# A change to a kernel

A Trainium2 kernel in Tile. Each change is traced through the code before it is run; then its result is given, and at the end why.

## The inputs

From the reference program:

~~~python
kernel_name = 'mk_xattn_ffn_d2_seqx_r8_87b434'
~~~

The reference program's inputs, by name, type and shape:

~~~text
x: float32 [32, 64, 512]
ctx_4096: float32 [32, 64, 512]
L0_xattn_Wq: float32 [512, 4096]
L0_xattn_bq: float32 [4096]
L0_xattn_Wkv: float32 [512, 2048]
L0_xattn_bkv: float32 [2048]
L0_xattn_Wo: float32 [4096, 512]
L0_xattn_bo: float32 [512]
L0_ffn_gate_w: float32 [512, 8]
L0_ffn_up_w: float32 [512, 1024]
L0_ffn_down_w: float32 [1024, 512]
L0_ffn_fc1_w: float32 [512, 256]
L0_ffn_fc2_w: float32 [256, 512]
L0_ffn_expert_w: float32 [256, 256]
L0_ffn_ln_gamma: float32 [512]
L0_ffn_ln_beta: float32 [512]
L1_xattn_wq: float32 [512, 512]
L1_xattn_wk: float32 [128, 512]
L1_xattn_wv: float32 [128, 512]
L1_xattn_wo: float32 [512, 512]
L1_xattn_ln_w: float32 [512]
L1_ffn_W_gate: float32 [512, 8]
L1_ffn_b_gate: float32 [8]
L1_ffn_W_e: float32 [8, 512, 512]
L1_ffn_b_e: float32 [8, 512]
~~~

## The kernel

This version passes the check below. Parts that the changes do not touch are left out, as marked.

~~~python
import math
from contextlib import ExitStack
import concourse.bass as bass
import concourse.tile as tile
from concourse import mybir
from concourse.masks import make_identity
from concourse._compat import with_exitstack
F32 = mybir.dt.float32
I32 = mybir.dt.int32
AF = mybir.ActivationFunctionType
ALU = mybir.AluOpType
AX = mybir.AxisListType
PSUM = bass.MemoryType.PSUM
P = 128
T = 2048
HID = 512
KT = HID // P
CH = 512
NC = T // CH
TT = CH // P
NG = 8
NE = 8
EPS = 1e-5
@with_exitstack
def layers(ctx: ExitStack, tc: tile.TileContext, a: dict, out: bass.AP):
    nc = tc.nc
    nc.scalar.preload_act_table_set("natural_log_exp_and_others")
    const = ctx.enter_context(tc.tile_pool(name="const", bufs=1))
    xpool = ctx.enter_context(tc.tile_pool(name="xres", bufs=1))
    small = ctx.enter_context(tc.tile_pool(name="small", bufs=4))
    banks = ExitStack()
    pools = {"psum": banks.enter_context(tc.tile_pool(name="psum", bufs=2, space=PSUM))}
    dram = ctx.enter_context(tc.tile_pool(name="dram", bufs=1, space=bass.MemoryType.DRAM))
    room = ExitStack()
    pools["work"] = room.enter_context(tc.tile_pool(name="work0", bufs=2))
    bufs = {"t8": 2, "t4": 2, "t2": 4}
    arena = xpool.tile([P, NE, KT, HID], F32, tag="arena", name="arena")
    cells = arena.rearrange("p e k n -> p (e k n)")
    def quarters(at, n):
        return cells[:, at : at + n * 512].rearrange("p (i k n) -> p i k n", k=2, n=256)
# ... lines 41 to 53 left out
    def t8(name):
        return pools["work"].tile([P, 4, 512], F32, tag="t8", name=name, bufs=bufs["t8"])
    def t4(name):
        return pools["work"].tile([P, 2, 512], F32, tag="t4", name=name, bufs=bufs["t4"])
    def t2(name):
        return pools["work"].tile([P, 512], F32, tag="t2", name=name, bufs=bufs["t2"])
    def ps_mm(name):
        return pools["psum"].tile(
            [P, 512], F32, tag="mm", name=name, bufs=pools.get("mm", 4)
        )
    def ps_sc(name):
        return pools["psum"].tile([P, 512], F32, tag="sc", name=name, bufs=2)
    def ps_sc2(name):
        return pools["psum"].tile([P, 2, 512], F32, tag="sc2", name=name, bufs=2)
    def ps_tr(name):
        return pools["psum"].tile([P, 512], F32, tag="tr", name=name, bufs=2)
    def accumulate(ps, pairs):
        for i, (lhsT, rhs) in enumerate(pairs):
            nc.tensor.matmul(ps, lhsT, rhs, start=(i == 0), stop=(i == len(pairs) - 1))
    def pin(ins):
        return tc.keep_in_program_order(ins)
    def accumulate_next(ps, pairs):
        for i, (lhsT, rhs) in enumerate(pairs):
            pin(
                nc.tensor.matmul(ps, lhsT, rhs, start=(i == 0), stop=(i == len(pairs) - 1))
            )
    weights = xpool.tile([P, 2, 5120], F32, tag="weights", name="weights")
    def rows(ap):
        return ap.rearrange("(k p) n -> p k n", p=P)
    def part(w, at, k, n):
        return w[:, at : at + k * n].rearrange("p (k n) -> p k n", k=k)
    def load_queries0(g, slot):
        wq = part(weights[:, slot], 0, KT, 512)
        nc.sync.dma_start(wq, rows(a["Wq"][:, g * 512 : (g + 1) * 512]))
        return wq
    def load_out0(g, slot):
        wo = part(weights[:, slot], 3072, 4, HID)
        nc.sync.dma_start(wo, rows(a["Wo"][g * 512 : (g + 1) * 512, :]))
        return wo
    def load_attn0(g, slot):
        return load_queries0(g, slot), load_out0(g, slot)
    def load_kv(g, value):
        w = part(weights[:, value], 2048, KT, 2 * P)
        at = (value * NG + g) * P
        nc.sync.dma_start(w, rows(a["Wkv"][:, at : at + 2 * P]))
        return w
    def load_up():
        w = weights[:, 0]
        up, latent = part(w, 0, KT, 1024), part(w, 4096, KT, 256)
        nc.sync.dma_start(up, rows(a["up_w"]))
        return up, latent
    def fold_latent(dst):
        fc1 = t4("fc1").rearrange("p a (b n) -> p (a b) n", n=256)
        nc.sync.dma_start(fc1, rows(a["fc1_w"]))
# ... lines 108 to 124 left out
    def load_down():
        w = weights[:, 1]
        down, fc2 = part(w, 0, 8, HID), part(w, 4096, 2, HID)
        nc.sync.dma_start(down, rows(a["down_w"]))
        nc.sync.dma_start(fc2, rows(a["fc2_w"]))
        return down, fc2
    def load_attn1():
        w = weights.rearrange("p i n -> p (i n)")
        kT = [w[:, i : i + CH] for i in (0, 512, 1024, 5632)]
        vb = [part(w, i, 8, P) for i in (1536, 2560, 3584, 4608)]
        wq, wo = part(w, 6144, KT, HID), part(w, 8192, 4, HID)
        wkv = t4("w_kv")
        wk, wv = (wkv[:, i, :].rearrange("p (k n) -> p k n", k=KT) for i in range(2))
        nc.sync.dma_start(wk, rows(a["wk1"]))
        nc.sync.dma_start(wv, rows(a["wv1"]))
        nc.sync.dma_start(wq, rows(a["wq1"]))
        nc.sync.dma_start(wo, rows(a["wo1"]))
        return wq, wk, wv, wo, kT, vb
    def load_experts(es):
        for e in es:
            nc.sync.dma_start(arena[:, e], rows(a["W_e"][e]))
    X = xpool.tile([P, NC * TT, HID], F32, tag="x", name="x")
    xs = [X[:, i, :] for i in range(NC * TT)]
    def load_ctx(c, dst):
        src = rows(a["ctxT"][:, c * CH : (c + 1) * CH])
        if len(dst.shape) == 4:
            for j in range(2):
                for i in range(2):
                    nc.sync.dma_start(
                        dst[:, 2 * j + i], src[:, 2 * j : 2 * j + 2, i * 256 : (i + 1) * 256]
                    )
        else:
            nc.sync.dma_start(dst, src)
# ... lines 158 to 168 left out
    def constant(name, shape, src):
        t = const.tile(shape, F32, tag=name, name=name)
        nc.gpsimd.dma_start(t, src)
        return t
    def gate_columns(name, src):
        t = const.tile([P, KT, 32], F32, tag=name, name=name)
        nc.gpsimd.memset(t, 0.0)
        nc.gpsimd.dma_start(t[:, :, 0:NE], rows(src))
        return t
    ident = const.tile([P, P], F32, tag="ident", name="ident")
    make_identity(nc, ident)
    bq = constant("bq", [P, 32], a["bqT"])
    bkv = constant("bkv", [P, 16], a["bkvT"])
    bo = constant("bo", [P, HID], a["bo"].broadcast_to([P, HID]))
    gate0 = gate_columns("gate0", a["gate_w"])
    ln_w = constant("ln_w", [P, KT], a["ln_wT"])
    gate1 = gate_columns("gate1", a["W_gate"])
    b_gate = constant("b_gate", [P, NE], a["b_gate"].broadcast_to([P, NE]))
    head_mask = const.tile([P, NG], F32, tag="head_mask", name="head_mask")
    nc.gpsimd.memset(head_mask, 1.0)
    nc.gpsimd.affine_select(
        out=head_mask, in_=head_mask, compare_op=ALU.is_ge, fill=0.0,
        base=0, pattern=[[-16, NG]], channel_multiplier=1,
    )
    nc.gpsimd.affine_select(
        out=head_mask, in_=head_mask, compare_op=ALU.is_ge, fill=0.0,
        base=15, pattern=[[16, NG]], channel_multiplier=-1,
    )
    odd_mask = const.tile([P, 2], F32, tag="odd_mask", name="odd_mask")
    nc.vector.tensor_reduce(
        odd_mask, head_mask.rearrange("p (i r) -> p r i", r=2), AX.X, ALU.add
    )
    pair_mask = const.tile([P, 32], F32, tag="pair_mask", name="pair_mask")
# ... lines 202 to 204 left out
    earlier = const.tile([P, NE, NE], F32, tag="earlier", name="earlier")
    nc.gpsimd.memset(earlier, 1.0)
    nc.gpsimd.affine_select(
        out=earlier, in_=earlier, compare_op=ALU.is_gt, fill=0.0,
        base=0, pattern=[[1, NE], [-1, NE]], channel_multiplier=0,
    )
    before = const.tile([P, P], F32, tag="before", name="before")
    nc.gpsimd.memset(before, 1.0)
    nc.gpsimd.affine_select(
        out=before, in_=before, compare_op=ALU.is_gt, fill=0.0,
        base=0, pattern=[[1, P]], channel_multiplier=-1,
    )
    ones = const.tile([P, P], F32, tag="ones", name="ones")
    nc.gpsimd.memset(ones, 1.0)
    steps = const.tile([P, 64], F32, tag="steps", name="steps")
    nc.gpsimd.iota(
        steps, pattern=[[1, 64]], base=0, channel_multiplier=0,
        allow_small_or_imprecise_dtypes=True,
    )
    FIRST = (NC - 1) * CH
    FULL = -(-(2 * FIRST - NE * (P - 1)) // P)
    COVER = (2 * FIRST + NE * (P - 1)) // P
    NB = (2 * T + NE * (P - 1)) // P
    xg = dram.tile([NE * T, HID], F32, name="xg")
    yg = dram.tile([NB * P, HID], F32, name="yg")
    start_row = const.tile([P, NE], F32, tag="start_row", name="start_row")
    nc.gpsimd.iota(
        start_row, pattern=[[T, NE]], base=0, channel_multiplier=0,
        allow_small_or_imprecise_dtypes=True,
    )
    zero = const.tile([P, P], F32, tag="zero", name="zero")
# ... lines 236 to 238 left out
    def clear_list(e):
        ins = nc.sync.dma_start(
            xg[e * T : (e + 1) * T, :].rearrange("(p m) (k n) -> p (m k) n", p=P, n=P),
            zero[:, None, :].broadcast_to([P, T // P * KT, P]),
        )
        clearings.append(ins.ins)
# ... lines 245 to 258 left out
    def gate_sums(parts, ps, name):
        for t in range(TT):
            s = slice(t * P, (t + 1) * P)
            pin(nc.tensor.transpose(ps[:, s], parts[:, s], ident))
        logits = small.tile([P, TT, NE], F32, tag="lg", name=f"lgs_{name}")
        pin(
            nc.vector.tensor_reduce(
                logits, ps.rearrange("p (t k e) -> p t e k", t=TT, k=KT)[:, :, 0:NE, :],
                AX.X, ALU.add,
            )
        )
        return logits
    def inv_sqrt(v, name):
        y = small.tile(v.shape, F32, tag="rsqrt", name=f"rs_{name}")
        nc.vector.tensor_scalar(
            y.bitcast(I32), v.bitcast(I32), -0.5, float(0x5F3759DF), ALU.mult, ALU.add
        )
        half = small.tile(v.shape, F32, tag="half", name=f"hf_{name}")
        nc.vector.tensor_scalar(half, v, -0.5, None, ALU.mult)
        u = small.tile(v.shape, F32, tag="newton", name=f"nw_{name}")
        for _ in range(3):
# ... lines 280 to 283 left out
    def first_inv_sqrt(v, name):
        y = small.tile(v.shape, F32, tag="rsqrt", name=f"rs_{name}")
        nc.scalar.activation(y, v, AF.Ln)
        nc.scalar.activation(y, y, AF.Exp, scale=-0.5)
        half = small.tile(v.shape, F32, tag="half", name=f"hf_{name}")
        nc.vector.tensor_scalar(half, v, -0.5, None, ALU.mult)
        u = small.tile(v.shape, F32, tag="newton", name=f"nw_{name}")
        nc.vector.tensor_tensor(u, y, y, ALU.mult)
        nc.vector.tensor_tensor(u, u, half, ALU.mult)
        nc.vector.scalar_tensor_tensor(y, u, 1.5, y, ALU.add, ALU.mult)
        return y
    def row_stats(tiles, name, rms=False, root=inv_sqrt, pinned=False):
        mv = small.tile([P, len(tiles), 2], F32, tag="mv", name=f"mv_{name}")
        for t, x in enumerate(tiles):
            st = small.tile([P, 6], F32, tag="bnst", name=f"st_{name}_{t}")
# ... lines 299 to 302 left out
        v = small.tile([P, len(tiles)], F32, tag="var", name=f"v_{name}")
# ... lines 304 to 310 left out
    def softmax(dst, ps, scale, name):
        d3 = dst.rearrange("p (g m) -> p g m", g=8)
        p3 = ps.rearrange("p (g m) -> p g m", g=8)
        mx = small.tile([P, 8], F32, tag="mx", name=f"mx_{name}")
        nc.vector.tensor_reduce(mx, p3, AX.X, ALU.max)
        nc.vector.tensor_tensor(d3, p3, mx[:, :, None].broadcast_to([P, 8, 64]), ALU.subtract)
        nc.scalar.activation(dst, dst, AF.Exp, scale=scale)
        sm = small.tile([P, 8], F32, tag="sm", name=f"sm_{name}")
        nc.vector.tensor_reduce(sm, d3, AX.X, ALU.add)
        rs = small.tile([P, 8], F32, tag="rs", name=f"rs_{name}")
        nc.vector.reciprocal(rs, sm)
        nc.vector.tensor_tensor(d3, d3, rs[:, :, None].broadcast_to([P, 8, 64]), ALU.mult)
    def chunk_stats(c, name, **how):
        return row_stats(xs[c * TT : (c + 1) * TT], name, **how)
    def q_heads(qT, h):
        v = qT.rearrange("p a (b n) -> p (a b) n", n=P)
        return v[:, (h // 2) * 8 : (h // 2) * 8 + 8, (h % 2) * 64 : (h % 2) * 64 + 64]
    def q_pair(qT, p, b):
        return qT.rearrange("p a (b n) -> p (a b) n", n=P)[:, p * 8 + b, :]
    def add_to_x(i, ps):
        nc.vector.tensor_tensor(xs[i], ps, xs[i], ALU.add)
    def left_sums(engine, a11, a12, a21, a22, sums):
        s1, s2, s4 = sums if isinstance(sums, list) else (sums[:, i] for i in range(3))
        engine.tensor_tensor(s1, a21, a22, ALU.add)
        engine.tensor_tensor(s2, s1, a11, ALU.subtract)
        engine.tensor_tensor(a21, a11, a21, ALU.subtract)
        engine.tensor_tensor(s4, a12, s2, ALU.subtract)
        return {"11": a11, "12": a12, "22": a22, "1": s1, "2": s2, "3": a21, "4": s4}
    def right_sums(engine, b11, b12, b21, b22, sums, t3=None):
        t1, t2, t4 = (sums[:, i] for i in range(3))
        t3 = b12 if t3 is None else t3
        engine.tensor_tensor(t1, b12, b11, ALU.subtract)
        engine.tensor_tensor(t2, b22, t1, ALU.subtract)
        engine.tensor_tensor(t3, b22, b12, ALU.subtract)
        engine.tensor_tensor(t4, b21, t2, ALU.subtract)
        return {"11": b11, "21": b21, "22": b22, "1": t1, "2": t2, "3": t3, "4": t4}
# ... lines 347 to 359 left out
    def w_quarters(w):
        return [w[:, 2 * i : 2 * i + 2, j * 256 : (j + 1) * 256] for i in range(2) for j in range(2)]
    class InOrder:
        def __init__(self, engine):
            self.engine = engine
        def tensor_tensor(self, *operands):
            pin(self.engine.tensor_tensor(*operands))
    adder = [InOrder(nc.gpsimd)]
    def add_bias(c):
        for x in xs[c * TT : (c + 1) * TT]:
            adder[0].tensor_tensor(x, x, bo, ALU.add)
# ... lines 371 to 398 left out
    def attn0_right(hx, engine):
        return right_sums(engine, hx[:, 0], hx[:, 1], hx[:, 2], hx[:, 3], hx[:, 4:7])
    kv_room = pools["work"].tile([P, 2, 2048], F32, tag="kv_room", name="kv_room", bufs=1)
# ... lines 402 to 409 left out
    kv_tiles = pools["work"].tile([P, 5, 512], F32, tag="kv", name="kv", bufs=1)
    kv_free, kv = list(range(5)), {}
    def kv_left(w, value):
        k11, k12, k21, k22 = (
            w[:, 2 * j : 2 * j + 2, i * P : (i + 1) * P] for i in range(2) for j in range(2)
        )
        return left_sums(adder[0], k11, k12, k21, k22, kv_sums[value])
    def ctx_right(c):
        x = ctx_q[c % 2]
        return right_sums(adder[0], x[:, 0], x[:, 1], x[:, 2], x[:, 3], ctx_sums[c % 2])
# ... lines 420 to 424 left out
        dst = [kv_tiles[:, kv[value, g + i, c], :] for i in range(2)]
# ... lines 426 to 440 left out
        def keep(ps, i, at):
            u = kept[at // 2][:, at % 2 * 256 : at % 2 * 256 + 256]
            if value:
                nc.scalar.copy(u, ps[:, 0:256])
            else:
                nc.scalar.activation(
                    u, ps[:, 0:256], AF.Identity, bias=bkv[:, g + i : g + i + 1]
                )
            return u
        def close(i, half, ps, u):
            ordered.tensor_tensor(
                dst[i][:, half * 256 : half * 256 + 256], ps[:, 0:256], u, ALU.add
            )
# ... lines 454 to 488 left out
    def kv_use(value, g, c):
        at = kv.pop((value, g, c))
        kv_free.append(at)
        return kv_tiles[:, at, :]
# ... lines 493 to 498 left out
        def with_bias(ps, heads, name):
            u = t2(f"{name}_{n}")
            for m in range(2):
                nc.scalar.activation(
                    u[:, m * 256 : (m + 1) * 256], ps[:, m * 256 : (m + 1) * 256], AF.Identity,
                    bias=bq[:, 4 * g + 2 * heads + m : 4 * g + 2 * heads + m + 1],
                )
            return u
        def close(heads, half, ps, u):
            pin(
                nc.vector.tensor_tensor(
                    q5[:, heads, :, 4 * half : 4 * half + 4, :],
                    ps.rearrange("p (m b q) -> p m b q", m=2, q=64),
                    u.rearrange("p (m b q) -> p m b q", m=2, q=64),
                    ALU.add,
                )
            )
# ... lines 516 to 540 left out
    def attn0_scores(g, c, qT):
        n = f"a{g}_{c}"
        kT = kv_use(0, g, c)
        at = t4(f"at_{n}")
        for p in range(2):
            sc = ps_sc(f"sc_{n}_{p}")
            for b in range(8):
                s = slice(b * 64, (b + 1) * 64)
                accumulate_next(sc[:, s], [(q_pair(qT, p, b), kT[:, s])])
            softmax(at[:, p, :], sc, 1.0 / math.sqrt(128), f"{n}_{p}")
        return at
    def attn0_turn(g, c, at):
        n = f"o{g}_{c}"
        atT = t4(f"atT_{n}").rearrange("p a (b q) -> p (a b) q", q=2 * P)
        atT = atT.rearrange("p t (i q) -> p t i q", i=2)
        for p in range(2):
            pt = ps_mm(f"pt_{n}_{p}").rearrange("p (t n) -> p t n", t=TT)
            for t in range(TT):
                pin(
                    nc.tensor.transpose(pt[:, t, :], at[:, p, t * P : (t + 1) * P], ident)
                )
            nc.scalar.copy(atT[:, :, p, :], pt)
        return atT
# ... lines 564 to 585 left out
        def add(tokens, half, ps):
            i = c * TT + 2 * tokens
            dst = X[:, i : i + 2, half * 256 : (half + 1) * 256]
            nc.vector.tensor_tensor(dst, ps.rearrange("p (m n) -> p m n", m=2), dst, ALU.add)
# ... lines 590 to 615 left out
    def open_visit(v):
        w = w_next
        k11, k12, k21, k22 = w_quarters(w[0])
        visits[v] = {"w": w, "q": left_sums(adder[0], k11, k21, k12, k22, wq_sums)}
    def kv_chunk(p, j):
        return 2 * (2 * p // NG) + j, 2 * p % NG
    def make_kv(value, p, j):
        c, g = kv_chunk(p, j)
        attn0_kv(value, g, c, kv_lefts[value], ctx_rights[c])
# ... lines 625 to 634 left out
    NP = NC // 2 * NG // 2
# ... lines 636 to 649 left out
        for _ in range(3):
            next(q, None)
        for _ in range(2):
# ... lines 653 to 660 left out
        for _ in range(3):
# ... lines 662 to 717 left out
    pools["work"] = ctx.enter_context(tc.tile_pool(name="work", bufs=2))
# ... lines 719 to 746 left out
    def ffn_route(c, parts):
        n = f"f{c}"
        logits = gate_sums(parts, ps_sc(f"lg_{n}"), n)
        top = small.tile([P, TT, NE], F32, tag="top", name=f"top_{n}")
        for t in range(TT):
            nc.vector.max(top[:, t, :], logits[:, t, :])
        rw = small.tile([P, TT], F32, tag="rw", name=f"rw_{n}")
        nc.vector.tensor_tensor(rw, top[:, :, 0], top[:, :, 1], ALU.add)
        return rw
# ... lines 756 to 768 left out
    def ffn_up(c, right):
        hs = [t8(f"hs_f{c}_{j}").rearrange("p i (k n) -> p i k n", k=2) for j in range(2)]
        def half(j):
            n, left = f"f{c}_{j}", ups[j]
            def keep(ps, name):
                u = t2(f"{name}_{n}")
                nc.scalar.copy(u, ps)
                return u
            def close(block, ps, u):
                h = hs[j][:, block].rearrange("p k n -> p (k n)")
                nc.vector.tensor_tensor(h, ps, u, ALU.add)
                nc.scalar.activation(h, h, AF.Relu)
                nc.gpsimd.tensor_tensor(h, h, h, ALU.mult)
# ... lines 782 to 807 left out
        for _ in range(7):
# ... lines 809 to 821 left out
        def both(left, right):
            return [(lefts[j][left], downs[j][right]) for j in range(2)]
        def add(tokens, half, ps):
            dst = s8[:, 2 * tokens : 2 * tokens + 2, half * 256 : (half + 1) * 256]
            nc.vector.tensor_tensor(dst, ps.rearrange("p (m n) -> p m n", m=2), dst, ALU.add)
# ... lines 827 to 873 left out
    pools["psum"] = banks.enter_context(tc.tile_pool(name="psum1", bufs=2, space=PSUM))
# ... lines 875 to 903 left out
    def norm_row(c, t, stats, h, i=None):
        mv, rstd = stats
        i = t if i is None else i
        pin(
            nc.vector.tensor_scalar(
                h, xs[c * TT + t], mv[:, i, 0:1], rstd[:, i : i + 1], ALU.subtract, ALU.mult
            )
        )
    def turn_row(t, h, res, name):
        pt = ps_tr(f"pt_{name}_{t}").rearrange("p (k n) -> p k n", k=KT)
        for k in range(KT):
            pin(
                nc.tensor.transpose(pt[:, k, :], h[:, k * P : (k + 1) * P], ident)
            )
        nc.scalar.copy(res[:, :, t * P : (t + 1) * P], pt)
    def attn1_mask(c, b):
        i = (c * 8 + b) % 4
        kb = key_slots[:, i * P : (i + 1) * P]
        pin(
            nc.gpsimd.tensor_tensor(
                kb.rearrange("p (r m) -> p r m", r=2),
                kT1[c][:, None, b * 64 : (b + 1) * 64].broadcast_to([P, 2, 64]),
                odd_mask[:, :, None].broadcast_to([P, 2, 64]),
                ALU.mult,
            )
        )
        return kb
    def attn1_scores(c, b, qT, kb):
# ... lines 932 to 940 left out
        for u in range(2):
            s4 = sc[u][:, :, 0:256].rearrange("p i (g m) -> p i g m", m=64)
            a4 = at[:, 2 * u : 2 * u + 2, :].rearrange("p i (g m) -> p i g m", m=64)
            mx = small.tile([P, 2, 4], F32, tag="mx", name=f"mx_{n}_{u}")
# ... lines 945 to 994 left out
    def attn1_out(k, oT, halves):
        for i in halves:
            pp = shared.pop() if shared else ps_mm(f"pp_{k}_{i}")[:, 0:256]
            ss = slice(256 * i, 256 * i + 256)
            accumulate_next(pp, [(oT[:, j, :], wo1[:, j, ss]) for j in range(4)])
            x = xs[k][:, ss]
            nc.vector.tensor_tensor(x, pp, x, ALU.add)
    def attn1_queries(c, rT, qT, j, halves):
        for i in halves:
            pq = ps_mm(f"pq_b{c}_{j}_{i}")
            shared[:] = [pq[:, 256:512]]
            pq = pq[:, 0:256]
            ss = slice(256 * i, 256 * i + 256)
            accumulate_next(
                pq, [(wq1[:, k, j * P : (j + 1) * P], rT[:, k, ss]) for k in range(KT)]
            )
            nc.scalar.copy(
                q_heads(qT, j)[:, 4 * i : 4 * i + 4], pq.rearrange("p (b q) -> p b q", q=64)
            )
    counts, slots = [], {}
    def route_parts(c, fT):
        n = f"e{c}"
        return gate_parts(gate1, lambda k: fT[:, k, :], ps_tr(f"gp_{n}"), n)
    def route_keep(c, parts):
# ... lines 1019 to 1025 left out
        rank = small.tile([P, TT, NE], F32, tag="rank", name=f"rank_{n}", bufs=2)
# ... lines 1027 to 1029 left out
        tmp = t2(f"cmp_{n}").rearrange("p (i t e f) -> p i t e f", i=2, t=TT, e=NE)
# ... lines 1031 to 1040 left out
        keep = small.tile([P, TT, NE], F32, tag="keep", name=f"keep_{n}")
        pin(nc.vector.tensor_scalar(keep, rank, 1.5, None, ALU.is_lt))
        return keep
    def route_places(c, keep):
# ... lines 1045 to 1049 left out
        tot = small.tile([P, 2, TT, NE], F32, tag="tot", name=f"tot_{n}", bufs=2)
        pin(nc.vector.tensor_copy(tot, cnt[:, 0:64].rearrange("p (i t e) -> p i t e", i=2, t=TT)))
        run = small.tile([P, TT + 1, NE], F32, tag="run", name=f"run_{n}", bufs=2)
        if counts:
            pin(nc.vector.tensor_copy(run[:, 0, :], counts[-1]))
        else:
            pin(nc.vector.memset(run[:, 0, :], 0.0))
        for t in range(TT):
            pin(nc.vector.tensor_tensor(run[:, t + 1, :], run[:, t, :], tot[:, 1, t, :], ALU.add))
        counts.append(run[:, TT, :])
        pos = small.tile([P, TT, NE], F32, tag="pos", name=f"pos_{n}")
        pin(nc.vector.tensor_tensor(pos, tot[:, 0], run[:, 0:TT, :], ALU.add))
        slots[c] = (pos, keep)
        return chosen(pos, keep, start_row, n)
    scatters, full_loads = {c: [] for c in range(NC)}, []
    def route_row(c, h, at, t, r):
# ... lines 1066 to 1075 left out
        if c == NC - 1:
            for load in full_loads:
                tc.declare_no_dep(ins, load, reason="rows of full blocks are others")
        for clearing in clearings:
            tc.add_manual_dep(ins, clearing.name, waits, reason="cleared before")
        scatters[c].append(ins)
    def chosen(pos, keep, offset, name):
        q = small.tile([P, TT, NE], F32, tag="q", name=f"q_{name}", bufs=2)
        if len(offset.shape) == 2:
            offset = offset[:, None, :].broadcast_to([P, TT, NE])
        pin(nc.vector.tensor_tensor(q, pos, offset, ALU.add))
        pin(nc.vector.tensor_tensor(q, q, keep, ALU.mult))
        two = small.tile([P, 2, TT], F32, tag="two", name=f"two_{name}", bufs=2)
        pin(nc.vector.tensor_reduce(two[:, 1, :], q, AX.X, ALU.max))
        pin(nc.vector.tensor_reduce(two[:, 0, :], q, AX.X, ALU.add))
        pin(nc.vector.tensor_tensor(two[:, 0, :], two[:, 0, :], two[:, 1, :], ALU.subtract))
        at = small.tile([P, 2, TT], I32, tag=f"at_{name}", name=f"at_{name}", bufs=1)
        pin(nc.vector.tensor_copy(at, two))
        return at
    def whole_blocks(dst, count, op, name):
        cmp = t2(f"cmp_{name}")[:, 0 : NE * 16].rearrange("p (e t) -> p e t", e=NE)
        first = 1 if op == ALU.is_ge else 0
        scaled = small.tile([P, NE], F32, tag="scaled", name=f"sc_{name}", bufs=2)
        pin(nc.vector.tensor_scalar(scaled, count, 1.0 / P, None, ALU.mult))
        pin(
            nc.vector.tensor_tensor(
                cmp, scaled[:, :, None].broadcast_to([P, NE, 16]),
                steps[:, None, first : first + 16].broadcast_to([P, NE, 16]), op,
            )
        )
        pin(nc.vector.tensor_reduce(dst, cmp, AX.X, ALU.add))
    num = const.tile([P, 3, NE], F32, tag="num", name="num")
    slot = const.tile([P, 3, NE], F32, tag="slot", name="slot")
    block = const.tile([P, 3, NE], F32, tag="block", name="block")
    shift = const.tile([P, 3, NE], F32, tag="shift", name="shift")
    def lay_class(k, before, name):
        tmp = t2(f"lay_{name}")[:, 0 : NE * NE].rearrange("p (e f) -> p e f", e=NE)
        pin(
            nc.vector.tensor_tensor(
                tmp, num[:, k, None, :].broadcast_to([P, NE, NE]), earlier, ALU.mult
            )
        )
        pin(nc.vector.tensor_reduce(slot[:, k, :], tmp, AX.X, ALU.add))
        if before is not None:
            pin(nc.vector.tensor_scalar(slot[:, k, :], slot[:, k, :], before, None, ALU.add))
        pin(nc.vector.tensor_tensor(shift[:, k, :], slot[:, k, :], block[:, k, :], ALU.subtract))
        pin(nc.vector.tensor_scalar(shift[:, k, :], shift[:, k, :], float(P), None, ALU.mult))
    def class_slots(j0, j1, classes, name):
        nb, ns = j1 - j0, classes * NE - 1
        flat = [x[0:1].rearrange("p k e -> p (k e)") for x in (num, slot, block)]
        tmp = t4(f"own_{name}").rearrange("p a n -> p (a n)")
        own = tmp[0:1, 0 : nb * ns].rearrange("p (j s) -> p j s", s=ns)
        ends = small.tile([1, 3, 3 * NE], F32, tag="ends", name=f"ends_{name}", bufs=1)[:, :, 0:ns]
        pin(nc.vector.tensor_tensor(ends[:, 0], flat[1][:, 0:ns], flat[0][:, 0:ns], ALU.add))
        pin(nc.vector.memset(ends[:, 1], 1.0))
        for k in range(1, classes):
            pin(nc.vector.memset(ends[:, 1, k * NE - 1 : k * NE], 1.0 - NE))
        pin(
            nc.vector.tensor_tensor(
                ends[:, 2], flat[2][:, 1 : ns + 1], flat[2][:, 0:ns], ALU.subtract
            )
        )
        pin(nc.vector.tensor_tensor(ends[:, 2], ends[:, 2], flat[0][:, 0:ns], ALU.subtract))
        at = small.tile([1, 2, 24], F32, tag="blk", name=f"blk_{name}", bufs=1)[:, :, 0:nb]
        for i in range(2):
            pin(
                nc.vector.tensor_tensor(
                    own,
                    ends[:, 0, None, :].broadcast_to([1, nb, ns]),
                    steps[0:1, j0:j1, None].broadcast_to([1, nb, ns]),
                    ALU.is_le,
                )
            )
            pin(
                nc.vector.tensor_tensor(
                    own, own, ends[:, 1 + i, None, :].broadcast_to([1, nb, ns]), ALU.mult
                )
            )
            pin(nc.vector.tensor_reduce(at[:, i, :], own, AX.X, ALU.add))
        e, b = at[:, 0, :], at[:, 1, :]
        pin(nc.vector.tensor_tensor(b, b, steps[0:1, j0:j1], ALU.add))
        pin(nc.vector.tensor_scalar(b, b, float(T // P - 1), float(P), ALU.min, ALU.mult))
        pin(nc.vector.scalar_tensor_tensor(b, e, float(T), b, ALU.mult, ALU.add))
        bi = small.tile([1, 2, 24], I32, tag="bi", name=f"bi_{name}", bufs=2)[:, :, 0:nb]
        pin(nc.vector.tensor_copy(bi, at))
        return bi
    def close_full():
        pin(nc.vector.memset(block[:, 0, :], 0.0))
        whole_blocks(num[:, 0, :], counts[NC - 2], ALU.is_ge, "full")
        lay_class(0, None, "0")
        yield
        whole_blocks(block[:, 2, :], counts[NC - 2], ALU.is_gt, "cover")
        pin(nc.vector.tensor_copy(block[:, 1, :], num[:, 0, :]))
        pin(nc.vector.tensor_tensor(num[:, 1, :], block[:, 2, :], num[:, 0, :], ALU.subtract))
        yield
        yield class_slots(0, FULL, 1, "full")
    def close_rest():
        whole_blocks(num[:, 2, :], counts[NC - 1], ALU.is_gt, "all")
        pin(nc.vector.tensor_tensor(num[:, 2, :], num[:, 2, :], block[:, 2, :], ALU.subtract))
        total = small.tile([P, 2], F32, tag="total", name="total", bufs=1)
        pin(nc.vector.tensor_reduce(total[:, 0:1], num[:, 0, :], AX.X, ALU.add))
        pin(nc.vector.tensor_reduce(total[:, 1:2], block[:, 2, :], AX.X, ALU.add))
        lay_class(1, total[:, 0:1], "1")
        lay_class(2, total[:, 1:2], "2")
        return class_slots(FULL, NB, 3, "rest")
    def token_rows(c):
        pos, keep = slots[c]
        k = 0 if c < NC - 1 else 1
        n = f"r{c}"
        wide = [P, TT, NE]
        edge = small.tile([P, 2, NE], F32, tag="edge", name=f"edge_{n}", bufs=2)
        pin(nc.vector.tensor_scalar(edge[:, 0, :], block[:, k + 1, :], float(P), None, ALU.mult))
        pin(nc.vector.tensor_tensor(edge[:, 1, :], shift[:, k, :], shift[:, k + 1, :], ALU.subtract))
        off = small.tile([P, TT, NE], F32, tag="off", name=f"off_{n}", bufs=2)
        pin(nc.vector.tensor_tensor(off, pos, edge[:, 0, None, :].broadcast_to(wide), ALU.is_lt))
        pin(nc.vector.tensor_tensor(off, off, edge[:, 1, None, :].broadcast_to(wide), ALU.mult))
        pin(
            nc.vector.tensor_tensor(
                off, off, shift[:, k + 1, None, :].broadcast_to(wide), ALU.add
            )
        )
        return chosen(pos, keep, off, n)
    def load_rows(j0, j1):
        base = 0 if j0 < FULL else FULL
        xr = t8(f"xr_{j0}")
        for j in range(j0, j1):
            v = nc.values_load(
                tables[base][0:1, 1, j - base : j - base + 1], engines=[mybir.EngineType.SP],
                min_val=0, max_val=NE * T - P,
                skip_runtime_bounds_check_because="an expert's list and a block within it",
            )
            load = nc.sync.dma_start(xr[:, j - j0, :], xg[bass.ds(v, P), :]).ins
            for c in range(NC):
                for ins in scatters[c]:
                    if j < FULL and c == NC - 1:
                        tc.declare_no_dep(load, ins, reason="rows of full blocks are others")
                    else:
                        tc.add_manual_dep(load, ins.name, waits, reason="all rows are written")
            if j < FULL:
                full_loads.append(load)
        return xr
    def block_turn(j, xr):
        pt = ps_tr(f"px_{j}").rearrange("p (k n) -> p k n", k=KT)
        for k in range(KT):
            pin(nc.tensor.transpose(pt[:, k, :], xr[:, k * P : (k + 1) * P], ident))
        xT = t2(f"xT_{j}").rearrange("p (k n) -> p k n", k=KT)
        nc.scalar.copy(xT, pt)
        return xT
    def block_expert(j, xT):
        base = 0 if j < FULL else FULL
        v = [
            nc.values_load(
                tables[base][0:1, 0, j - base : j - base + 1], engines=[e],
                min_val=0, max_val=NE - 1,
                skip_runtime_bounds_check_because="a count of lists, less than NE",
            )
            for e in (mybir.EngineType.PE, mybir.EngineType.DVE)
        ]
        py = ps_mm(f"py_{j}")
# ... lines 1235 to 1237 left out
        )
        y = t2(f"y_{j}")
        pin(nc.vector.tensor_tensor(y, py, be1[:, bass.ds(v[1], 1), :], ALU.add))
        nc.scalar.activation(y, y, AF.Relu, scale=0.5)
        nc.scalar.dma_start(yg[j * P : (j + 1) * P, :], y)
    def gather(c, t, at, ys):
        slots_of = COVER if c < NC - 1 else NB
        for r in range(2):
            nc.gpsimd.indirect_dma_start(
                out=ys[:, r, :],
                out_offset=None,
                in_=yg[0 : slots_of * P, :],
                in_offset=bass.IndirectOffsetOnAxis(ap=at[:, r, t : t + 1], axis=0),
            )
    def combine(c, t, ys):
        x = xs[c * TT + t]
        pin(nc.vector.tensor_tensor(ys[:, 0, :], ys[:, 0, :], ys[:, 1, :], ALU.add))
        pin(nc.vector.tensor_tensor(x, x, ys[:, 0, :], ALU.add))
        nc.sync.dma_start(out[(c * TT + t) * P : (c * TT + t + 1) * P, :], x)
# ... lines 1257 to 1259 left out
    def rows_step(c, t0):
        n = f"b{c}"
        if t0 == 0:
            prep["rT", c] = t8(f"rT_{n}")
        prep["hb", c, t0] = [t2(f"h_{n}_{t}") for t in (t0, t0 + 1)]
        for i in range(2):
            norm_row(c, t0 + i, prep["stats", c], prep["hb", c, t0][i])
    def turn_step(c, t0):
        for i in range(2):
            turn_row(t0 + i, prep["hb", c, t0][i], prep["rT", c], f"b{c}")
    def route_step(c, step):
        n = f"e{c}"
        if step in ("rows0", "rows2"):
            t0 = int(step[-1])
            if t0 == 0:
                prep["h"] = route_rows if c < NC - 2 else t8(f"h_{n}")
            stats = row_stats(
                [xs[c * TT + t0 + i] for i in range(2)], f"{n}_{t0}", root=first_inv_sqrt
            )
            for i in range(2):
                norm_row(c, t0 + i, stats, prep["h"][:, t0 + i, :], i)
        elif step in ("turn0", "turn2"):
            t0 = int(step[-1])
            if t0 == 0:
                prep["fT"] = route_T if c < NC - 2 else t8(f"fT_{n}")
            for t in (t0, t0 + 1):
                turn_row(t, prep["h"][:, t, :], prep["fT"], n)
        elif step == "logits":
            prep["parts"] = route_parts(c, prep["fT"])
        elif step == "ranks":
            prep["keep"] = route_keep(c, prep["parts"])
        elif step == "places":
            at = route_places(c, prep["keep"])
            sends.extend((c, prep["h"], at, t, r) for t in range(TT) for r in range(2))
    sends, tables, kb, ats = [], {}, {}, {}
    vs = [attn1_keys(0)]
    prep["rT", 0] = t8("rT_b0")
    for t in range(TT):
        turn_row(t, rows_b0[t], prep["rT", 0], "b0")
# ... lines 1299 to 1316 left out
    ROUTE = {
        0: ["rows0"], 1: ["turn0"], 3: ["rows2"], 4: ["turn2"], 5: ["logits"], 6: ["places"]
    }
    ROUTE_LAST = {0: ["rows0"], 1: ["turn0"], 2: ["turn2"], 3: ["logits"]}
    mixes = {}
    def mix_slot(k):
        if k % 4 == 0 and k // 4 == NC - 1:
            last = t8("mix_last")
            mixes.update({k + i: last[:, i, :] for i in range(4)})
        return mixes.get(k, mix_slots[k % 4]).rearrange("p (j q) -> p j q", j=4)
    oTs = {}
    NI = 8 * NC
    for i in range(NI + 1):
# ... lines 1330 to 1332 left out
        if i < NI:
            ats[i] = attn1_scores(c, b, prep["qT", c], kb.pop(i))
        if i in (1, 3):
            attn1_blocks((i + 3) // 2, *vs[(i + 3) // 2])
        if i > 0:
            atT = attn1_turn(*divmod(i - 1, 8), ats.pop(i - 1))
        if c + 1 < NC:
            if b == 0:
                prep["qT", c + 1] = t8(f"qT_b{c + 1}")
            attn1_queries(c + 1, prep["rT", c + 1], prep["qT", c + 1], b // 2, (b % 2,))
        if 0 < c < NC:
            for step in (ROUTE if c + 1 < NC else ROUTE_LAST).get(b, ()):
                route_step(c - 1, step)
        if c + 2 < NC:
            if b == 4:
                prep["stats", c + 2] = chunk_stats(c + 2, f"b{c + 2}", rms=True)
            elif b == 5:
                rows_step(c + 2, 0)
            elif b == 6:
                turn_step(c + 2, 0)
                rows_step(c + 2, 2)
            elif b == 7:
                turn_step(c + 2, 2)
        if c == NC - 1 and b == 1:
            for e in range(NE):
                nc.sync.dma_start(
                    be1[:, e, :], a["b_e"][e : e + 1, :].broadcast_to([P, HID])
                )
        if i > 0:
# ... lines 1362 to 1364 left out
        if i > 2:
            k = (i - 3) // 2
            if c == NC - 1 and b > 0 or c == NC:
                if i % 2 == 1:
                    attn1_out(k, oTs.pop(k), (0, 1))
            else:
                attn1_out(k, oTs[k], (1 - i % 2,))
        if 0 < c < NC and b == (5 if c + 1 < NC else 3):
            route_step(c - 1, "ranks")
        elif c == NC - 1 and b == 4:
            route_step(c - 1, "places")
        if c == NC - 1 and b == 1:
            route_step(c - 1, "rows2")
        if c == NC - 1 and b == 5:
            closing = close_full()
        if c == NC - 1 and b >= 5:
            tables[0] = next(closing)
        if c == NC - 1 and b == 7:
            route_step(NC - 1, "rows0")
        for _ in range(2 if c + 1 < NC else 3):
            if sends:
                route_row(*sends.pop(0))
        if c == NC - 1 and b == 1:
            load_experts(range(5, NE))
    assert not sends
    xr, turned, waiting, back = {}, None, [], 0
    def send_back(c, t):
        nonlocal back
        ys = weights[:, 1, back % 5 * 1024 : (back % 5 + 1) * 1024]
        back += 1
        ys = ys.rearrange("p (r n) -> p r n", r=2)
        gather(c, t, slots[c], ys)
        waiting.append((c, t, ys))
    between = {
        2: ["rows2"], 5: ["turn2"], 6: ["logits"], 7: ["ranks"],
        8: ["places"],
    }
    left = [(c, t) for c in range(NC - 1) for t in range(TT)]
    loads = [(j, min(j + 4, FULL)) for j in range(0, FULL, 4)]
    loads += [(j, min(j + 4, NB)) for j in range(FULL, NB, 4)]
    for m in range(NB + 1):
        xT = turned
        if m < NB:
            if loads and loads[0][0] == m:
                j0, j1 = loads.pop(0)
                rows_m = load_rows(j0, j1)
                xr.update({j: rows_m[:, j - j0, :] for j in range(j0, j1)})
            if m == 0:
                route_step(NC - 1, "turn0")
            turned = block_turn(m, xr.pop(m))
        if m > 0:
            block_expert(m - 1, xT)
        if m == 1:
            attn1_out(NC * TT - 1, oTs.pop(NC * TT - 1), (0, 1))
        for step in between.get(m, ()):
            route_step(NC - 1, step)
        for _ in range(2):
            if sends:
                route_row(*sends.pop(0))
        if m == 9:
            tables[FULL] = close_rest()
        elif m > 16 and m - 17 < NC:
            slots[m - 17] = token_rows(m - 17)
        if m >= COVER and left:
            for _ in range(2 - m % 2):
                if left:
                    send_back(*left.pop(0))
        for _ in range(2 - m % 2 if COVER + 2 <= m < NB else 0):
            combine(*waiting.pop(0))
    assert not sends and not left
    for t in range(TT):
        send_back(NC - 1, t)
        combine(*waiting.pop(0))
    while waiting:
        combine(*waiting.pop(0))
def kernel(
    x, ctx_4096, L0_xattn_Wq, L0_xattn_bq, L0_xattn_Wkv, L0_xattn_bkv, L0_xattn_Wo,
# ... lines 1442 to 1444 left out
):
# ... lines 1446 to 1477 left out
    for name, v in laid.items():
        v = np.ascontiguousarray(v)
        arrays[f"in_{name}"] = v
        aps[name] = nc.dram_tensor(
            f"in_{name}", v.shape, mybir.dt.from_np(v.dtype), kind="ExternalInput"
        ).ap()
    out = nc.dram_tensor("out_0", (T, HID), F32, kind="ExternalOutput").ap()
# ... lines 1485 to 1489 left out
~~~

## The check

Each version is built for the chip and then run in the instruction-level simulator with its race detector on. The run must end, and the outputs must be finite and agree with the reference within bounds. A version can fail by a data race, a semaphore race, a deadlock, NaN or inf, wrong values, a read of memory that it has not written, or a refusal by the build. The simulator fills memory that was never written with NaN and refuses most reads of bytes that still belong to an earlier tile. Tile gives a tile its slot at its first write; tiles of one tag take their slots in the order in which the code first writes them, while other ready work may be reordered; a deadlock over slots is found when the kernel is built.

## Change 1, to the kernel above

~~~diff
--- before.py
+++ after.py
@@ -224,6 +224,7 @@
     FIRST = (NC - 1) * CH
     FULL = -(-(2 * FIRST - NE * (P - 1)) // P)
     COVER = (2 * FIRST + NE * (P - 1)) // P
+    EARLY = max((2 * (NC - 2) * CH + NE * (P - 1)) // P, FULL + NE)
     NB = (2 * T + NE * (P - 1)) // P
     xg = dram.tile([NE * T, HID], F32, name="xg")
     yg = dram.tile([NB * P, HID], F32, name="yg")
@@ -1104,28 +1105,43 @@
             )
         )
         pin(nc.vector.tensor_reduce(dst, cmp, AX.X, ALU.add))
-    num = const.tile([P, 3, NE], F32, tag="num", name="num")
-    slot = const.tile([P, 3, NE], F32, tag="slot", name="slot")
-    block = const.tile([P, 3, NE], F32, tag="block", name="block")
-    shift = const.tile([P, 3, NE], F32, tag="shift", name="shift")
-    def lay_class(k, before, name):
+    num = const.tile([P, 6, NE], F32, tag="num", name="num")
+    slot = const.tile([P, 6, NE], F32, tag="slot", name="slot")
+    block = const.tile([P, 6, NE], F32, tag="block", name="block")
+    shift = const.tile([P, 6, NE], F32, tag="shift", name="shift")
+    begun = const.tile([P, 2, NE], F32, tag="begun", name="begun")
+    full = const.tile([P, NE], F32, tag="full", name="full")
+    late = const.tile([P, 3, NE], F32, tag="late", name="late")
+    ends_at = const.tile([P, 6], F32, tag="ends_at", name="ends_at")
+    def sums_before(dst, count, name):
         tmp = t2(f"lay_{name}")[:, 0 : NE * NE].rearrange("p (e f) -> p e f", e=NE)
         pin(
             nc.vector.tensor_tensor(
-                tmp, num[:, k, None, :].broadcast_to([P, NE, NE]), earlier, ALU.mult
-            )
-        )
-        pin(nc.vector.tensor_reduce(slot[:, k, :], tmp, AX.X, ALU.add))
-        if before is not None:
-            pin(nc.vector.tensor_scalar(slot[:, k, :], slot[:, k, :], before, None, ALU.add))
+                tmp, count[:, None, :].broadcast_to([P, NE, NE]), earlier, ALU.mult
+            )
+        )
+        pin(nc.vector.tensor_reduce(dst, tmp, AX.X, ALU.add))
+    def lay_class(k, name):
+        sums_before(slot[:, k, :], num[:, k, :], name)
+        if k > 0:
+            pin(
+                nc.vector.tensor_scalar(
+                    slot[:, k, :], slot[:, k, :], ends_at[:, k - 1 : k], None, ALU.add
+                )
+            )
+        pin(
+            nc.vector.tensor_tensor(
+                ends_at[:, k : k + 1], slot[:, k, NE - 1 : NE], num[:, k, NE - 1 : NE], ALU.add
+            )
+        )
         pin(nc.vector.tensor_tensor(shift[:, k, :], slot[:, k, :], block[:, k, :], ALU.subtract))
         pin(nc.vector.tensor_scalar(shift[:, k, :], shift[:, k, :], float(P), None, ALU.mult))
     def class_slots(j0, j1, classes, name):
         nb, ns = j1 - j0, classes * NE - 1
         flat = [x[0:1].rearrange("p k e -> p (k e)") for x in (num, slot, block)]
-        tmp = t4(f"own_{name}").rearrange("p a n -> p (a n)")
+        tmp = t8(f"own_{name}").rearrange("p a n -> p (a n)")
         own = tmp[0:1, 0 : nb * ns].rearrange("p (j s) -> p j s", s=ns)
-        ends = small.tile([1, 3, 3 * NE], F32, tag="ends", name=f"ends_{name}", bufs=1)[:, :, 0:ns]
+        ends = small.tile([1, 3, 6 * NE], F32, tag="ends", name=f"ends_{name}", bufs=1)[:, :, 0:ns]
         pin(nc.vector.tensor_tensor(ends[:, 0], flat[1][:, 0:ns], flat[0][:, 0:ns], ALU.add))
         pin(nc.vector.memset(ends[:, 1], 1.0))
         for k in range(1, classes):
@@ -1160,40 +1176,74 @@
         pin(nc.vector.tensor_copy(bi, at))
         return bi
     def close_full():
-        pin(nc.vector.memset(block[:, 0, :], 0.0))
-        whole_blocks(num[:, 0, :], counts[NC - 2], ALU.is_ge, "full")
-        lay_class(0, None, "0")
+        v = nc.vector
+        whole_blocks(full, counts[NC - 2], ALU.is_ge, "full")
+        pin(v.tensor_tensor(num[:, 0, :], begun[:, 0, :], full, ALU.min))
+        pin(v.memset(block[:, 0, :], 0.0))
+        lay_class(0, "0")
         yield
-        whole_blocks(block[:, 2, :], counts[NC - 2], ALU.is_gt, "cover")
-        pin(nc.vector.tensor_copy(block[:, 1, :], num[:, 0, :]))
-        pin(nc.vector.tensor_tensor(num[:, 1, :], block[:, 2, :], num[:, 0, :], ALU.subtract))
+        c, behind = late[:, 0, :], late[:, 1, :]
+        pin(v.tensor_tensor(c, full, num[:, 0, :], ALU.subtract))
+        sums_before(behind, c, "c")
+        pin(v.tensor_scalar(behind, behind, ends_at[:, 0:1], -1.0, ALU.add, ALU.mult))
+        pin(v.tensor_scalar(behind, behind, float(FULL), 0.0, ALU.add, ALU.max))
+        pin(v.tensor_tensor(num[:, 1, :], behind, c, ALU.min))
+        pin(v.tensor_copy(block[:, 1, :], num[:, 0, :]))
+        lay_class(1, "1")
         yield
-        yield class_slots(0, FULL, 1, "full")
+        yield class_slots(0, FULL, 2, "full")
     def close_rest():
-        whole_blocks(num[:, 2, :], counts[NC - 1], ALU.is_gt, "all")
-        pin(nc.vector.tensor_tensor(num[:, 2, :], num[:, 2, :], block[:, 2, :], ALU.subtract))
-        total = small.tile([P, 2], F32, tag="total", name="total", bufs=1)
-        pin(nc.vector.tensor_reduce(total[:, 0:1], num[:, 0, :], AX.X, ALU.add))
-        pin(nc.vector.tensor_reduce(total[:, 1:2], block[:, 2, :], AX.X, ALU.add))
-        lay_class(1, total[:, 0:1], "1")
-        lay_class(2, total[:, 1:2], "2")
-        return class_slots(FULL, NB, 3, "rest")
+        v = nc.vector
+        whole_blocks(begun[:, 1, :], counts[NC - 2], ALU.is_gt, "cover")
+        pin(v.tensor_tensor(num[:, 2, :], begun[:, 0, :], num[:, 0, :], ALU.subtract))
+        pin(v.tensor_tensor(num[:, 3, :], late[:, 0, :], num[:, 1, :], ALU.subtract))
+        pin(v.tensor_tensor(num[:, 4, :], begun[:, 1, :], full, ALU.subtract))
+        pin(v.tensor_tensor(num[:, 4, :], num[:, 4, :], num[:, 2, :], ALU.subtract))
+        whole_blocks(num[:, 5, :], counts[NC - 1], ALU.is_gt, "all")
+        pin(v.tensor_tensor(num[:, 5, :], num[:, 5, :], begun[:, 1, :], ALU.subtract))
+        pin(v.tensor_copy(block[:, 2, :], full))
+        pin(v.tensor_tensor(block[:, 3, :], num[:, 0, :], num[:, 1, :], ALU.add))
+        pin(v.tensor_copy(block[:, 4, :], full))
+        pin(v.tensor_copy(block[:, 5, :], begun[:, 1, :]))
+        for k in range(2, 6):
+            lay_class(k, str(k))
+        pin(v.tensor_tensor(late[:, 1, :], shift[:, 2, :], shift[:, 4, :], ALU.subtract))
+        pin(v.tensor_tensor(late[:, 1, :], late[:, 1, :], num[:, 2, :], ALU.mult))
+        pin(v.tensor_tensor(late[:, 2, :], late[:, 1, :], shift[:, 4, :], ALU.add))
+        return class_slots(FULL, NB, 6, "rest")
     def token_rows(c):
         pos, keep = slots[c]
-        k = 0 if c < NC - 1 else 1
         n = f"r{c}"
         wide = [P, TT, NE]
-        edge = small.tile([P, 2, NE], F32, tag="edge", name=f"edge_{n}", bufs=2)
-        pin(nc.vector.tensor_scalar(edge[:, 0, :], block[:, k + 1, :], float(P), None, ALU.mult))
-        pin(nc.vector.tensor_tensor(edge[:, 1, :], shift[:, k, :], shift[:, k + 1, :], ALU.subtract))
+        if c < NC - 2:
+            top, below = shift[:, 2, :], [(block[:, 2, :], shift[:, 0, :])]
+        elif c == NC - 2:
+            top, below = late[:, 2, :], [
+                (block[:, 2, :], shift[:, 3, :]),
+                (block[:, 3, :], shift[:, 1, :]),
+                (block[:, 1, :], shift[:, 0, :]),
+            ]
+        else:
+            top, below = shift[:, 5, :], [(block[:, 5, :], late[:, 2, :])]
         off = small.tile([P, TT, NE], F32, tag="off", name=f"off_{n}", bufs=2)
-        pin(nc.vector.tensor_tensor(off, pos, edge[:, 0, None, :].broadcast_to(wide), ALU.is_lt))
-        pin(nc.vector.tensor_tensor(off, off, edge[:, 1, None, :].broadcast_to(wide), ALU.mult))
-        pin(
-            nc.vector.tensor_tensor(
-                off, off, shift[:, k + 1, None, :].broadcast_to(wide), ALU.add
-            )
-        )
+        low = small.tile([P, TT, NE], F32, tag="low", name=f"low_{n}", bufs=2)
+        pin(nc.vector.tensor_copy(off, top[:, None, :].broadcast_to(wide)))
+        for i, (edge_block, own_shift) in enumerate(below):
+            edge = small.tile([P, 2, NE], F32, tag="edge", name=f"edge_{n}_{i}", bufs=2)
+            pin(nc.vector.tensor_scalar(edge[:, 0, :], edge_block, float(P), None, ALU.mult))
+            pin(nc.vector.tensor_tensor(edge[:, 1, :], own_shift, top, ALU.subtract))
+            pin(
+                nc.vector.tensor_tensor(
+                    low, pos, edge[:, 0, None, :].broadcast_to(wide), ALU.is_lt
+                )
+            )
+            pin(
+                nc.vector.tensor_tensor(
+                    low, low, edge[:, 1, None, :].broadcast_to(wide), ALU.mult
+                )
+            )
+            pin(nc.vector.tensor_tensor(off, off, low, ALU.add))
+            top = own_shift
         return chosen(pos, keep, off, n)
     def load_rows(j0, j1):
         base = 0 if j0 < FULL else FULL
@@ -1241,7 +1291,7 @@
         nc.scalar.activation(y, y, AF.Relu, scale=0.5)
         nc.scalar.dma_start(yg[j * P : (j + 1) * P, :], y)
     def gather(c, t, at, ys):
-        slots_of = COVER if c < NC - 1 else NB
+        slots_of = EARLY if c < NC - 2 else COVER if c < NC - 1 else NB
         for r in range(2):
             nc.gpsimd.indirect_dma_start(
                 out=ys[:, r, :],
@@ -1375,6 +1425,8 @@
             route_step(c - 1, "places")
         if c == NC - 1 and b == 1:
             route_step(c - 1, "rows2")
+        if c == NC - 2 and b == 7:
+            whole_blocks(begun[:, 0, :], counts[NC - 3], ALU.is_gt, "early")
         if c == NC - 1 and b == 5:
             closing = close_full()
         if c == NC - 1 and b >= 5:
@@ -1425,11 +1477,10 @@
             tables[FULL] = close_rest()
         elif m > 16 and m - 17 < NC:
             slots[m - 17] = token_rows(m - 17)
-        if m >= COVER and left:
-            for _ in range(2 - m % 2):
-                if left:
-                    send_back(*left.pop(0))
-        for _ in range(2 - m % 2 if COVER + 2 <= m < NB else 0):
+        if m >= EARLY and left:
+            assert m >= COVER or left[0][0] < NC - 2
+            send_back(*left.pop(0))
+        if m >= EARLY + 2 and waiting:
             combine(*waiting.pop(0))
     assert not sends and not left
     for t in range(TT):
~~~

### Trace

1. Hunks in order.
 - Constants: `EARLY` is new; `FIRST`, `FULL`, `COVER`, `NB` stay.
 - `num`, `slot`, `block`, `shift` grow from 3 to 6 classes; new const tiles `begun`, `full`, `late`, `ends_at`; `sums_before` split out; `lay_class` chains through `ends_at`.
 - `class_slots`: `own` moves from tag t4 to t8; `ends` is 48 wide.
 - `close_full`, `close_rest`: new class definitions; tile `total` gone.
 - `token_rows`: a chain of edges, new tag `low`, several `edge` tiles.
 - `gather`: smaller `in_` range for c < NC-2.
 - Main loop: `whole_blocks(begun[:, 0, :], ...)` at c == NC-2, b == 7.
 - Block loop: `send_back` and `combine` start earlier.

2. Constants by hand. FIRST = 1536. FULL = ceil((3072-1016)/128) = ceil(16.06) = 17. COVER = 4088//128 = 31. NB = 5112//128 = 39. EARLY = max(3064//128, 25) = max(23, 25) = 25.

3. Classes per expert, with B0 = ceil(counts[1]/128), F = floor(counts[2]/128), B1 = ceil(counts[2]/128).
 - Class 0 is min(B0, F), from block 0.
 - Class 1 is a part of F - n0, from block n0.
 - Class 2 is B0 - n0, from block F.
 - Class 3 is the rest of F - n0.
 - Class 4 is B1 - F - n2.
 - Class 5 is the remainder, from B1.

 Is class 2 rightly placed at F? It is nonzero only where B0 > F, and then n0 = F. Since counts[2] >= counts[1], it is at most 1. Where n2 = 1, B1 - F = 1 and n4 = 0, so class 4 is never negative. The classes tile the blocks.

4. Does the first table of 17 slots hold only full blocks? `behind` becomes (sum before + n0 total) times -1, plus 17, clipped at 0; `num[:, 1, :]` is min(behind, c). The sum of classes 0 and 1 is 17 when n0 <= 17, because the sum of F is at least 17. It is n0 itself when n0 > 17. Slots 0..16 therefore lie in classes 0 and 1, all full after three chunks. That keeps `declare_no_dep(load, ins, ...)` against the last chunk's scatters true.

5. Does every row of chunks 0 and 1 lie below 25 blocks? They occupy classes 0 and 2. With n0 <= 17 the end is 17 + n2 <= 25. With n0 > 17 it is the sum of B0, at most 23. So `yg[0 : slots_of * P, :]` with 25 covers them. Chunk 2 lies in classes 0..4, whose sum is the sum of B1, at most 31 = COVER. In bounds.

6. `class_slots`, first call: nb 17, ns 15, 255 elements. It reads flat entries 0..15 of `num`, `slot`, `block`, classes 0 and 1. Those are written by the two earlier stages of `close_full`, `lay_class(1, "1")` included. Second call: nb 22, ns 47, 1034 elements. A t4 tile holds 1024, a t8 tile 2048, so the move fits. Entries at 7, 15, 23, 31, 39 get -7, returning the expert index to 0 at each class boundary. The block sum adds block[s+1] - block[s] - num[s] and finally j, which is j - slot + block since slot[s+1] = slot[s] + num[s]. `ends_at` supplies that link between classes, and all six classes are laid before the call. Width 24 of `blk` covers 22.

7. `token_rows`. Chunk 0 or 1: pos < F*128 takes shift 0, else shift 2. An early token below F lies below min(B0, F), so this is right. Chunk 2: off = top + (s3-top)[pos<F] + (s1-s3)[pos<n0+n1] + (s0-s1)[pos<n0]; the edges nest, and `top = own_shift` telescopes. `late[:, 2, :]` is shift 4 + n2*(shift 2 - shift 4), the right class at block F. Chunk 3: below B1 its block is F, served by the same `late`, else shift 5. All shifts and edges are multiples of 128 within a few thousand, exact in fp32.

8. Lifetime of counts. `counts[NC - 3]` is appended by "places" of chunk 1 at c = 2, b = 6, and read at c = 2, b = 7. Tag `run` has two buffers. Chunk 3's run at m = 8 takes a slot other than chunk 2's, so does `counts[NC - 2]` survive to `close_rest` at m = 9? The live tiles then are chunk 2's and chunk 3's, exactly two. It survives.

9. The generator: created at b = 5, `next` at b = 5, 6, 7, with three yields; the last gives `tables[0]`. `begun[:, 0, :]` is written by pinned DVE work earlier. Good.

10. Slots of t8. `own_full` is written at c = 3, b = 7, before `h_e3`. Held around then are qT_b3 (its last scores come earlier in that iteration), the mix tile `mix_last`, and perhaps h_e2, whose sends end at b = 6 (3, 3, 2). fT_e2 ended at "logits", b = 3. Four live t8 tiles already arise at b = 2, which points to four slots; the line setting that is left out. Could `own_full` make fT_e3 at m = 0 wait on `mix_last`, whose reader, if oTs are the mix slots, is `attn1_out` at m = 1 behind pinned transposes? Under a fixed rotation it would, and the two ps_tr banks would then block. Slots come from a free pool, however. `own_full` is read only by pinned DVE instructions ahead of `h_e3` and of the `bi` that xr_0 needs, so it is released. At m = 0 the live set is mix_last, h_e3, xr_0, fT_e3: four, the same as before the change.

11. `own_rest` at m = 9: h_e3 is live until its sends at m = 11, xr_8 until m = 11; fT_e3 ended at m = 6 and xr_4 at m = 7. A slot is free; xr_12 follows it in order. Six short t2 tiles in `close_rest` are DVE only. If one needs xT_9's slot, block 9's matmuls do not need any later DVE work, so no cycle appears. The t2 use at c = 2, b = 7 is equally short; attn1's own t2 users are left out.

12. Block loop. `send_back` runs at m = 25..36: chunk 0 at 25..28, chunk 1 at 29..32, chunk 2 at 33..36. The assertion holds at 29, 30 (c = 1) and from 31 on. At m = 25 `block_expert(24)` has already been traced, so all writes of yg rows below 25*128 precede the gather and Tile orders them. Chunk 2 at m = 33 has slots 0..32 written. `combine` at m = 27..38 empties twelve entries, guarded by `waiting`. At most three of the five `ys` places are in use. `slots` are rewritten at m = 17..20, well before 25.

13. Operands: `ends_at[:, 0:1]` is a [P, 1] fp32 scalar beside an fp32 immediate. The Trainium skill's VectorE page allows [P, 1] operands and immediates as scalars, and starts all these tiles at partition 0, so no quadrant mismatch arises. `low` and `off` are in place, element for element, and Tile emits the semaphores. Growth is about a KiB per partition; the total cannot be formed.

14. Weighing. Index algebra, bounds, write order and lifetimes close. The riskiest new access is the early gather of 25 blocks, closed by `max(..., FULL + NE)` with the clip in `num[:, 1, :]`. The remaining doubt is t8 allocation around `own_full`, a possible slot deadlock. The forecast is a pass.

Verdict before the run: it passes the check (chance of passing: 77 in 100).

### Result

The version passed the check. It also gave the right result on a Trainium2 chip.

## Why change 1 passed

A near version read memory that it had not written, or went out of bounds:

~~~text
RuntimeError: Attempt to read data for sbuf tensor block_8237 (id: 735) accessed memory that's uninitialized
~~~

From that version to this one:

~~~diff
--- before.py
+++ after.py
@@ -1180,4 +1180,5 @@
         whole_blocks(full, counts[NC - 2], ALU.is_ge, "full")
         pin(v.tensor_tensor(num[:, 0, :], begun[:, 0, :], full, ALU.min))
+        pin(v.memset(block[:, 0, :], 0.0))
         lay_class(0, "0")
         yield
@@ -1188,5 +1189,4 @@
         pin(v.tensor_scalar(behind, behind, float(FULL), 0.0, ALU.add, ALU.max))
         pin(v.tensor_tensor(num[:, 1, :], behind, c, ALU.min))
-        pin(v.memset(block[:, 0, :], 0.0))
         pin(v.tensor_copy(block[:, 1, :], num[:, 0, :]))
         lay_class(1, "1")
~~~

The easiest place to break is the first stage of `close_full`. `lay_class(0, "0")` ends by computing `shift[:, k, :]` from `slot[:, k, :]` and `block[:, k, :]`, so with k = 0 it reads `block[:, 0, :]`. The only write of that row is `pin(v.memset(block[:, 0, :], 0.0))`, and here it stands just before the call. The memset is traced first and on the same tile, so Tile makes the read wait for it, and the row is zero when it is read.

The near version put that memset after `num[:, 1, :]` in the second stage, beyond the first `yield` and after the `lay_class(0, "0")` call. Its message names `block_8237` and uninitialized memory; the reader is not named, but in the near version that subtraction is the only read of a row of `block` that comes before the row's write. The deciding rule, from the message, is that a Vector instruction's read of a tile needs an earlier write of the same bytes through that tile. What the near version would do on a chip was not run.

The later rows obey the same order: `block[:, 1, :]` is copied before `lay_class(1, "1")`, and rows 2 to 5 are written before the loop `for k in range(2, 6)`.

The trace in hindsight. The forecast was right, but the order that the near version breaks was only half closed. Step 6 says the entries of `block` are "written by the two earlier stages"; that is true for `class_slots`, yet no step checks the read of `block[:, 0, :]` inside `lay_class(0, "0")`. Step 6 is also slightly off where the first call "reads flat entries 0..15" of all three tables: `num` and `slot` are sliced `0:ns`, entries 0 to 14, and only `block` is read to 15; nothing rests on it. Steps 3 to 5, 8 and 12 recount correctly and close the algebra, the bounds, `counts` and the gather.

Step 13 is false where it says the VectorE page "starts all these tiles at partition 0": the page states no tile's start; the start at partition 0 comes from the code's shapes and slices.

Step 10's four t8 slots rest on left-out lines. The result settles its doubt and step 11's: no slot deadlock arose.

To carry over. When a helper that reads several rows of a shared table is called in stages across `yield`s, check for each call that every row it reads, a constant zero row included, is written before that call and not merely somewhere in the same generator.
